# A change to a kernel

A Trainium2 kernel in raw Bass. Each change is traced through the code before it is run; then its result is given, and at the end why.

## The inputs

From the reference program:

~~~python
kernel_name = 'mk_vit_tower_cls_d1_tok_img1024_r4_9b7a0b'
~~~

The reference program's inputs, by name, type and shape:

~~~text
x: float32 [32, 3, 96, 96]
cls_tok: float32 [1, 1, 256]
L0_tok_W: float32 [768, 256]
L0_tok_b: float32 [256]
L0_tok_cls_token: float32 [1, 1, 256]
L0_tok_pos_embedding: float32 [1, 37, 256]
L0_tok_gamma: float32 [256]
L0_tok_beta: float32 [256]
L0_attn_W_in: float32 [256, 256]
L0_attn_W_k: float32 [256, 256]
L0_attn_W_v: float32 [256, 256]
L0_attn_W_q: float32 [256, 256]
L0_attn_W_beta: float32 [256, 256]
L0_attn_b_beta: float32 [8, 32]
L0_attn_W_out: float32 [256, 256]
L0_ffn_wq: float32 [256, 256]
L0_ffn_wk: float32 [256, 256]
L0_ffn_wv: float32 [256, 256]
L0_ffn_wo: float32 [256, 256]
L0_ffn_w_router: float32 [256, 8]
L0_ffn_wg: float32 [8, 256, 704]
L0_ffn_wu: float32 [8, 256, 704]
L0_ffn_wd: float32 [8, 704, 256]
L0_ffn_g1: float32 [256]
L0_ffn_g2: float32 [256]
~~~

## The kernel

This version passes the check below. Parts that the changes do not touch are left out, as marked.

~~~python
from contextlib import ExitStack
import concourse.bass as bass
from concourse import mybir
from concourse.alu_op_type import AluOpType as ALU
ACT = mybir.ActivationFunctionType
AX = mybir.AxisListType
F32 = mybir.dt.float32
BF16 = mybir.dt.bfloat16
ds = bass.ds
P = 128
IMAGES = 32
PATCHES = 36
# ... lines 13 to 20 left out
NH_CELL, NCELL = 8, 32
B4 = P // NCELL
B8 = IMAGES // B4
CHUNK = B8 * T
# ... lines 25 to 27 left out
HID = 704
# ... lines 29 to 48 left out
def tokens_stage(nc, d, ps, h_all, zT, ident, later):
    GROUP = 4
    GROUPS = PAIRS // GROUP
    with Mem(nc, "tokens") as m:
# ... lines 53 to 114 left out
        def _(dve):
# ... lines 116 to 130 left out
            def group(g, first):
# ... lines 132 to 138 left out
                for s in range(GROUP):
                    dve.tensor_scalar(n1[:, s], row(h_all, GROUP * g + s), mv[:, 0, s, 0:1], rs[:, 0, s:s + 1],
                                      ALU.subtract, ALU.mult).then_inc(n_ready, 1)
                for s in range(GROUP):
                    dve.wait_ge(n_ready, GROUP * g + s + 1)
                    dve.tensor_tensor(n2[:, s], n1[:, s], gamma[:], ALU.mult).then_inc(g_ready, 1)
# ... lines 145 to 151 left out
                for s in range(GROUP):
                    if not first:
                        dve.wait_ge(zt_done, GROUP * g + (s + 1 - GROUP))
                    dve.tensor_scalar(z[:, s], row(h_all, GROUP * g + s), mv[:, 1, s, 0:1], rs[:, 1, s:s + 1],
                                      ALU.subtract, ALU.mult).then_inc(z_ready, 1)
# ... lines 157 to 177 left out
def projections_stage(nc, d, ps, zT, wt, wts_in, kn, qn, v_rows, vrow, states):
# ... lines 179 to 187 left out
    with Mem(nc, "projections") as m:
# ... lines 189 to 211 left out
        def _(sp):
# ... lines 213 to 221 left out
            for kind, i in PLAN:
                if kind == "k":
                    turn(qn, qT, i, qc_ready, EC * (i + 1))
# ... lines 225 to 298 left out
            def keys_queries(n):
                for c in range(EC):
                    j = EC * n + c
                    act.wait_ge(q_done, j + 1)
                    act.activation(qT[:, c, cols(n)], ps[:, 2 + j % 2, 0:CHUNK], ACT.Copy, scale=0.5).then_inc(qc_ready, 1)
                for c in range(EC):
                    j = EC * n + c
                    act.wait_ge(k_done, j + 1)
                    if j >= 2:
                        act.wait_ge(n2_done, j - 1)
                    act.activation(sq[:, j % 2], ps[:, 4 + j % 2, 0:CHUNK], ACT.Square, scale=0.5).then_inc(sq_ready, 1)
                    act.activation(kT[:, c, cols(n)], ps[:, 4 + j % 2, 0:CHUNK], ACT.Copy, scale=0.5).then_inc(kc_ready, 1)
                for c in range(EC):
                    j = EC * n + c
                    act.wait_ge(n2_done, j + 1)
                    act.activation(nrm[:, c, cols(n)], ps[:, 6 + j % 2, 0:CHUNK], ACT.Sqrt).then_inc(n_ready, 1)
            for j, (n, c) in enumerate(cells):
                act.wait_ge(mm_done, j + 1)
                if j >= 2:
                    act.wait_ge(xp_ready, j - 1)
                act.activation(half[:, j % 2], ps[:, j % 2, 0:CHUNK], ACT.Tanh, scale=0.5).then_inc(th_ready, 1)
            for kind, i in PLAN:
                if kind == "k":
                    keys_queries(i)
                    continue
                for step, tile in ((squash, i), (part0, i - 1), (part1, i - 2)):
                    if 0 <= tile < TILES:
                        step(tile)
        @block.vector
        def _(dve):
            def biased(i):
                s, rows = i % RING, size(i)
                dve.wait_ge(vb_done, i + 1)
                if i >= RING:
                    dve.wait_ge(r1_ready, i - RING + 1)
                    dve.wait_ge(p0_ready, i - RING + 1)
                dve.scalar_tensor_tensor(out=vb[0:rows, s, E:], in0=ps[0:rows, i % 2, E:], scalar=0.5, in1=bb[0:rows],
                                         op0=ALU.mult, op1=ALU.add).then_inc(bx_ready, 1)
            def sigmoid(i):
                s, rows = i % RING, size(i)
                dve.wait_ge(bt_ready, i + 1)
                dve.tensor_scalar(vb[0:rows, s, E:], vb[0:rows, s, E:], 0.5, 0.5, ALU.mult, ALU.add).then_inc(b_ready, 1)
            def rest0(i):
                s, rows = i % RING, size(i)
                dve.wait_ge(p0_ready, i + 1)
                if i >= RING:
                    dve.wait_ge(p2_ready, i - RING + 1)
                dve.tensor_tensor(rest[0:rows, s], vb[0:rows, s], parts[0:rows, s, 0], ALU.subtract).then_inc(r1_ready, 1)
            def normalised(n):
                dve.wait_ge(n_ready, EC * (n + 1))
                dve.tensor_scalar(nrm[:, :, cols(n)], nrm[:, :, cols(n)], 1e-6, None, ALU.add).then_inc(e_ready, 1)
                dve.wait_ge(e_ready, n + 1)
                dve.reciprocal(nrm[:, :, cols(n)], nrm[:, :, cols(n)]).then_inc(r_ready, 1)
                dve.wait_ge(r_ready, n + 1)
                dve.wait_ge(kc_ready, EC * (n + 1))
                dve.tensor_tensor(kT[:, :, cols(n)], kT[:, :, cols(n)], nrm[:, :, cols(n)], ALU.mult
                                  ).then_inc(k_ready, 1)
            for j, (n, c) in enumerate(cells):
                dve.wait_ge(th_ready, j + 1)
                dve.scalar_tensor_tensor(out=xpT[:, c, cols(n)], in0=half[:, j % 2], scalar=1.0,
                                         in1=ps[:, j % 2, 0:CHUNK], op0=ALU.add, op1=ALU.mult).then_inc(xp_ready, 1)
            for kind, i in PLAN:
                if kind == "k":
                    normalised(i)
                    continue
                for step, tile in ((biased, i), (sigmoid, i - 1), (rest0, i - 2)):
                    if 0 <= tile < TILES:
                        step(tile)
        @block.gpsimd
        def _(pool):
            pool.memset(vrow[:].rearrange("q s b k m -> q (s b k m)"), 0.0).then_inc(zeroed, 1)
            for S in states:
                pool.memset(S[:], 0.0).then_inc(zeroed, 1)
            pool.wait_ge(zeroed, 3)
            for i in range(TILES):
                s, rows = i % RING, size(i)
                pool.wait_ge(p1_ready, i + 1)
                pool.tensor_tensor(parts[0:rows, s, 2], rest[0:rows, s], parts[0:rows, s, 1], ALU.subtract
                                   ).then_inc(p2_ready, 1)
def scan_stage(nc, d, ps, kn, qn, v_rows, o_rows, vrow, S, const, const_in):
# ... lines 379 to 384 stand in the diff
        Qb = [m.sb(f"s_times_q{a}", [P, N]) for a in range(2)]
# ... lines 386 to 394 stand in the diff
        def st(ap):
            return ap.rearrange("q (b h i) -> q b h i", b=HALF, h=NH_CELL)
        def vec(ap, t, a):
            v = ap[:].rearrange("q h (b t) -> q b h t", t=T)[:, HALF * a:HALF * a + HALF, :, ds(t, 1)]
            return v.broadcast_to([P, HALF, NH_CELL, NCELL])
        def D(a):
            return ps[:, 2 * a:2 * a + 2, :].rearrange("q n (b h i) -> q (n b) h i", h=NH_CELL, i=NCELL)
        def cycles(eng, cycle, first=4, last=LAST + 1):
            for c in range(first):
                cycle(c, c % 2)
            with eng.Fori(first // 2, LAST // 2) as i:
                for s in range(2):
                    cycle(2 * i + s, s, i)
            for c in range(2 * (LAST // 2), last + 1):
                cycle(c, c % 2)
        @block.sync
        def _(sp):
            rows = v_rows.rearrange("(g b t) (a n) -> a g b t n", g=B4, t=T, a=PARTS)
            def load(t, s):
                for a in range(PARTS):
                    sp.dma_start(vrow[B4 * a:B4 * a + B4, s].rearrange("q b k m -> q b (k m)"),
                                 rows[a][:, :, ds(t, 1), :].rearrange("g b t n -> g b (t n)")).then_inc(row_in[s], 16)
            def store(t, s):
                for k in range(4):
                    sp.dma_start(o_rows.rearrange("(g k b) t n -> k g b t n", g=B4, k=4)[k][:, :, ds(t, 1), :]
                                 .rearrange("g b t n -> g b (t n)"), obuf[4 * k:4 * k + 4, s]).then_inc(stored[s], 16)
            load(0, 0)
            load(1, 1)
            def cycle(c, s, i=None):
                if i is not None or c >= 2:
                    sp.wait_ge(o_out, c - 1)
                    store(c - 2, s)
                if i is not None or c + 2 <= LAST:
                    sp.wait_ge(v1_done, c + 1)
                    load(c + 2, s)
            cycles(sp, cycle, last=LAST + 2)
            for s in range(2):
                sp.wait_ge(stored[s], 16 * 4 * (T // 2))
        @block.gpsimd
# ... lines 434 to 444 stand in the diff
                act.wait_ge(beta_done, 2 * c + 1 + a)
# ... lines 446 to 453 stand in the diff
                    act.wait_ge(o_done[1], c - 1)
                    if i is not None or c >= 4:
                        stores = (c // 2 if i is None else i) - 1
                        act.wait_ge(stored[s], 64 * stores)
# ... lines 458 to 467 stand in the diff
            cycles(act, cycle, last=LAST + 2)
        @block.vector
        def _(dve):
            def s_kn(a, c, first):
                if not first:
                    dve.wait_ge(s_ready[a], c)
                dve.tensor_tensor(st(Pb[a][:]), st(S[a][:]), vec(kn, c, a), ALU.mult).then_inc(p_ready[a], 1)
            def s_q(a, t, first):
# ... lines 476 to 482 stand in the diff
                dve.wait_ge(u_ready[a], t + 1)
                dve.wait_ge(t_ready[a], t + 1)
                dve.tensor_tensor(Tb[a][:], ps[:, 2 * a:2 * a + 2, :].rearrange("q n x -> q (n x)"), Tb[a][:],
                                  ALU.add).then_inc(a_ready[a], 1)
            def cycle(c, s, i=None):
                front, back = i is not None or c <= LAST, i is not None or c >= 1
                if front:
                    s_kn(0, c, i is None and c == 0)
                if back:
                    s_q(0, c - 1, i is None and c == 1)
                    update(1, c - 1)
                if front:
                    update(0, c)
                    s_kn(1, c, i is None and c == 0)
                if back:
                    s_q(1, c - 1, i is None and c == 1)
            cycles(dve, cycle)
        @block.tensor
        def _(pe):
            pe.wait_ge(const_in, 48)
            def rows(kind, a, s, bank, more):
                for n in range(2):
                    b = HALF * a + 2 * n
                    mm = pe.matmul(ps[:, bank + n, :].rearrange("q (b m) -> q b m", b=2), sel[:],
                                   vrow[:, s, b:b + 2, kind, :], start=True, stop=not more)
                return mm
            def sums(a):
                for n in range(2):
                    mm = pe.matmul(ps[:, 2 * a + n, :], neg[:], Pb[a][:, 512 * n:512 * n + 512], start=False, stop=True)
                mm.then_inc(r_done[a], 1)
            def outs(a, s):
                for n in range(2):
                    k = 2 * a + n
                    mm = pe.matmul(ps[:, 6 + s, :], osel[:, k, :], Qb[a][:, 512 * n:512 * n + 512],
                                   start=(k == 0), stop=(k == 3))
                mm.then_inc(o_done[a], 1)
            def cycle(c, s, i=None):
                front, back = i is not None or c <= LAST, i is not None or c >= 1
                if front:
                    pe.wait_ge(p_ready[0], c + 1)
                    sums(0)
                    pe.wait_ge(beta_ready, 2 * c + 1)
# ... lines 525 to 530 stand in the diff
                if front:
                    if back:
                        pe.wait_ge(a_ready[1], c)
                    rows(0, 1, s, 2, True).then_inc(v1_done, 1)
                if i is not None or c < LAST:
                    passes = (c + 1) // 2 if i is None else i + s
                    pe.wait_ge(row_in[1 - s], 48 * passes + 48)
                    pe.wait_ge(a_ready[0], c + 1)
                    rows(0, 0, 1 - s, 0, True)
                    pe.wait_ge(beta_ready, 2 * c + 2)
                    rows(1, 0, 1 - s, 4, False).then_inc(beta_done, 1)
                if front:
                    pe.wait_ge(p_ready[1], c + 1)
# ... lines 544 to 549 stand in the diff
            rows(0, 0, 0, 0, True)
            cycles(pe, cycle)
def row(ap, p):
    return ap[:, ds(p, 1), :].rearrange("q a e -> q (a e)")
def ring(eng, step, count=PAIRS):
    for s in range(2):
        step(s, s, True)
    with eng.Fori(1, count // 2) as i:
        for s in range(2):
            step(2 * i + s, s, False)
def cell_output_stage(nc, d, ps, o_pad, h_all, xh_all, xnT, ident, wd, w_late, x_slots):
    GROUP = 4
    GROUPS = PAIRS // GROUP
    CT, Y, XT = 0, 2, 6
    with Mem(nc, "cell_output") as m:
        wo = m.sb("w_out_t", [P, EC, E])
        g1 = m.sb("g1_cols", [P, EC])
        o = m.sb("o_all", [P, PAIRS, E])
        th, a = m.sb("o_tanh", [P, GROUP, E]), m.sb("o_gate", [P, GROUP, E])
        cell = m.sb("cell", [P, GROUP, E])
        cellT = m.sb("cellT", [P, GROUP, E])
        stats, mv = m.sb("h1_stats", [P, GROUP, 6]), m.sb("h1_mv", [P, GROUP, 2])
        ve, sd, rs, vr, ms, rm, rr = (m.sb(n, [P, GROUP]) for n in (
            "h1_ve", "h1_sd", "h1_rs", "h1_vr", "xh_ms", "xh_rms", "xh_rrms"))
        xn = m.sb("xn", [P, GROUP, E])
        zero = m.sb("empty_slot", [P, E])
        (w_in, zeroed, zero_ready, emptied, th_ready, a_ready, c_ready, ct_done, ct_out, y_done, h_ready, st_ready,
         mv_ready, ve_ready, sd_ready, rs_ready, xh_ready, vr_ready, ms_ready, rm_ready, rr_ready, xn_ready, xt_done,
         xt_out) = (
            m.sem(n) for n in (
                "w_in", "zeroed", "zero_ready", "emptied", "th_ready", "a_ready", "c_ready", "ct_done", "ct_out",
                "y_done", "h_ready", "st_ready", "mv_ready", "ve_ready", "sd_ready", "rs_ready", "xh_ready",
                "vr_ready", "ms_ready", "rm_ready", "rr_ready", "xn_ready", "xt_done", "xt_out"))
        o_in = [m.sem("o_in_first"), m.sem("o_in_rest")]
        block = m.stack.enter_context(nc.Block())
        def bank(first_bank, s):
            return ps[:, first_bank + s % 2, 0:E]
        @block.sync
        def _(sp):
            images = o_pad.rearrange("(p k) t m -> k t p m", k=2)
            for g in range(GROUPS):
                sp.wait_ge(zeroed, g + 1)
                for k in range(2):
                    sp.dma_start(o[SLOT * k:SLOT * k + T, g * GROUP:(g + 1) * GROUP],
                                 images[k][:, g * GROUP:(g + 1) * GROUP]).then_inc(o_in[min(g, 1)], 16)
                if g == 0:
                    sp.dma_start(wo[:], d["W_out"]).then_inc(w_in, 16)
                    sp.dma_start(g1[:], d["g1"]).then_inc(w_in, 16)
            sp.dma_start(wd[:], d["wd"]).then_inc(w_late, 16)
            sp.wait_ge(zero_ready, 1)
            sp.dma_start(x_slots.rearrange("(n q) e -> q n e", q=P),
                         zero[:].rearrange("q (a e) -> q a e", a=1).broadcast_to([P, TILES, E])).then_inc(emptied, 16)
            sp.wait_ge(emptied, 16)
        @block.scalar
        def _(act):
            def tanh(g, first):
                act.wait_ge(o_in[0 if first else 1], 32 if first else 32 * (GROUPS - 1))
                for s in range(GROUP):
                    if not first:
                        act.wait_ge(a_ready, GROUP * g + (s + 1 - GROUP))
                    act.activation(th[:, s], row(o, GROUP * g + s), ACT.Tanh, scale=0.5).then_inc(th_ready, 1)
            def copy_cell(g, first):
                for s in range(GROUP):
                    act.wait_ge(ct_done, GROUP * g + s + 1)
                    if not first:
                        act.wait_ge(y_done, GROUP * g + (s + 1 - GROUP))
                    act.activation(cellT[:, s], bank(CT, s), ACT.Copy).then_inc(ct_out, 1)
            def copy_xn(g):
                for s in range(GROUP):
                    act.wait_ge(xt_done, GROUP * g + s + 1)
                    src = bank(XT, s).rearrange("q (c i t) -> q c i t", c=EC, i=2)
                    for c in range(EC):
                        cp = act.activation(pair_columns(xnT, GROUP * g + s)[:, c], src[:, c, :, 0:T], ACT.Copy,
                                            scale=g1[:, c:c + 1])
                    cp.then_inc(xt_out, 1)
            def roots(g):
                act.wait_ge(ve_ready, g + 1)
                act.activation(sd[:], ve[:], ACT.Sqrt).then_inc(sd_ready, 1)
                act.wait_ge(ms_ready, g + 1)
                act.activation(rm[:], ms[:], ACT.Sqrt).then_inc(rm_ready, 1)
            tanh(0, True)
            tanh(1, False)
# ... lines 632 to 635 left out
            with act.Fori(1, GROUPS - 1) as g:
                tanh(g + 1, False)
# ... lines 638 to 682 left out
        def _(dve):
# ... lines 684 to 689 left out
            def front(g, first):
                for s in range(GROUP):
# ... lines 692 to 694 left out
                    dve.scalar_tensor_tensor(out=a[:, s], in0=th[:, s], scalar=1.0, in1=row(o, GROUP * g + s), op0=ALU.add,
                                             op1=ALU.mult).then_inc(a_ready, 1)
                for s in range(GROUP):
                    dve.wait_ge(a_ready, GROUP * g + s + 1)
                    if not first:
                        dve.wait_ge(ct_done, GROUP * g + (s + 1 - GROUP))
                    dve.scalar_tensor_tensor(out=cell[:, s], in0=a[:, s], scalar=0.5, in1=row(o, GROUP * g + s), op0=ALU.mult,
                                             op1=ALU.mult).then_inc(c_ready, 1)
            def back(g, first):
# ... lines 704 to 718 left out
                dve.tensor_tensor(vr[:], mv[:, :, 1], rs[:], ALU.mult).then_inc(vr_ready, 1)
                dve.wait_ge(vr_ready, 2 * g + 1)
                dve.tensor_tensor(vr[:], vr[:], rs[:], ALU.mult).then_inc(vr_ready, 1)
                dve.wait_ge(vr_ready, 2 * g + 2)
                dve.tensor_scalar(ms[:], vr[:], EPS_RMS, None, ALU.add).then_inc(ms_ready, 1)
                for s in range(GROUP):
                    dve.tensor_scalar(row(xh_all, GROUP * g + s), row(h_all, GROUP * g + s), mv[:, s, 0:1],
                                      rs[:, s:s + 1], ALU.subtract, ALU.mult).then_inc(xh_ready, 1)
# ... lines 727 to 729 left out
                for s in range(GROUP):
# ... lines 731 to 733 left out
                    dve.tensor_scalar(xn[:, s], row(xh_all, GROUP * g + s), rr[:, s:s + 1], None, ALU.mult
# ... lines 735 to 742 left out
def rotary_stage(nc, d, ps, xnT, qr, kr):
    NW = CHUNK
    cells = [(n, c) for n in range(TOKENS // NW) for c in range(EC)]
    with Mem(nc, "rotary") as m:
# ... lines 747 to 770 left out
        def _(dve):
# ... lines 772 to 774 left out
            for j, (n, c) in enumerate(cells):
# ... lines 776 to 778 left out
                for k in range(2):
                    for t, table, bank, ready in ((t1, cos, k, t1_ready), (t2, sin, 2 + k, t2_ready)):
                        dve.tensor_tensor(t[:, j % 2, k].rearrange("q (a t) -> q a t", t=T),
                                          ps[:, 4 * (j % 2) + bank, 0:NW].rearrange("q (a t) -> q a t", t=T),
                                          tab(table), ALU.mult).then_inc(ready, 1)
# ... lines 784 to 792 left out
def attention_stage(nc, d, ps, xnT, qr, kr, h_all, xh_all, ss, ident):
    W = HG * T
    with Mem(nc, "attention") as m:
# ... lines 796 to 810 left out
        (c_in, zeroed, x_ready, q_ready, k_ready, v_done, v_out, s_done, sc_ready, mx_ready, sub_ready, p_ready,
         sum_ready, ri_ready, pt_done, pt_out, pv_done, at_ready, at_done, at_out, wo_done, hh_ready, r_ready,
         ss_ready) = (m.sem(n) for n in (
            "c_in", "zeroed", "x_ready", "q_ready", "k_ready", "v_done", "v_out", "s_done", "sc_ready", "mx_ready",
            "sub_ready", "p_ready", "sum_ready", "ri_ready", "pt_done", "pt_out", "pv_done", "at_ready", "at_done",
# ... lines 816 to 818 left out
        def cycles(eng, cycle):
            for c in range(4):
                cycle(c, c % 2, False)
            with eng.Fori(2, PAIRS // 2) as i:
                for s in range(2):
                    cycle(2 * i + s, s, True)
            cycle(PAIRS, 0, False)
            cycle(PAIRS + 1, 1, False)
# ... lines 827 to 833 left out
        def _(pool):
# ... lines 835 to 838 left out
            def prepare(p, s, first):
# ... lines 840 to 846 left out
                pool.tensor_copy(q[:, s].rearrange("q c (i t) -> q c i t", i=2)[:, :, :, 0:T], pair_columns(qr, p)).then_inc(q_ready, 1)
                for c in range(EC):
                    for k in range(2):
                        keys = kr[:, c, ds(2 * T * p + T * k, T)].rearrange("q (a t) -> q a t", a=1)
                        mask = hmask[:].rearrange("q (h a) -> q h a", a=1)
                        mul = pool.tensor_tensor(km[:, s, c, k], keys.broadcast_to([P, HG, T]),
                                                 mask.broadcast_to([P, HG, T]), ALU.mult)
# ... lines 854 to 856 left out
        def _(pe):
            pe.wait_ge(c_in, 64)
            def cycle(c, s, loop):
# ... lines 860 to 866 left out
                if has(c, loop, 1):
                    pe.wait_ge(p_ready, c)
# ... lines 869 to 874 left out
                if has(c, loop, 0):
# ... lines 876 to 883 left out
                    pe.wait_ge(q_ready, c + 1)
# ... lines 885 to 910 left out
            cycles(pe, cycle)
        @block.scalar
        def _(act):
            def cycle(c, s, loop):
# ... lines 915 to 923 left out
                if has(c, loop, 0):
# ... lines 925 to 938 left out
                    act.activation(pr[:, s, :, 0:T], sc[:, s], ACT.Exp, scale=float(DH) ** -0.5).then_inc(p_ready, 1)
# ... lines 940 to 945 left out
            cycles(act, cycle)
            act.wait_ge(ss_ready, PAIRS)
        @block.vector
        def _(dve):
# ... lines 950 to 954 left out
            def cycle(c, s, loop):
                if has(c, loop, 1):
                    dve.wait_ge(p_ready, c)
# ... lines 958 to 962 left out
                if has(c, loop, 0):
                    dve.wait_ge(s_done, c + 1)
                    if loop or c > 1:
                        dve.wait_ge(p_ready, c - 1)
# ... lines 967 to 975 left out
                if has(c, loop, 1):
# ... lines 977 to 980 left out
                    dve.tensor_tensor(at[:, 1 - s].rearrange("q (h e) -> q h e", e=DH),
                                      ps[:, PV, 0:E].rearrange("q (h e) -> q h e", e=DH),
                                      per_head(ri, 1 - s, DH), ALU.mult).then_inc(at_ready, 1)
# ... lines 984 to 989 left out
            cycles(dve, cycle)
            dve.wait_ge(r_ready, PAIRS)
def router_stage(nc, d, ps, h_all, xh_all, ss, wg, wu, w_in, slot_hi, slot_lo, w_hi, w_lo, tile_expert, x_slots, ident):
    with Mem(nc, "router") as m:
# ... lines 994 to 1004 left out
        before, allones = m.sb("rows_before", [P, P]), m.sb("all_ones", [P, P])
        valid, off = m.sb("valid_rows", [P, 1]), m.sb("off_slots", [P, 1])
        starts, index = m.sb("tile_starts", [P, TOKENS // P + 1]), m.sb("tile_index", [P, TILES])
        cnt, end, first = (m.sb(n, [P, EXPERTS]) for n in ("tiles_of", "tile_end", "first_slot"))
# ... lines 1009 to 1069 left out
        def _(dve):
# ... lines 1071 to 1076 left out
            dve.tensor_scalar(ms[:], ss[:], 1.0 / E, EPS_RMS, ALU.mult, ALU.add).then_inc(ms_ready, 1)
# ... lines 1078 to 1081 left out
            def scaled(p, s, first):
                if not first:
                    dve.wait_ge(xt_done, p - 1)
                dve.scalar_tensor_tensor(out=xf[:, s], in0=row(xh_all, p), scalar=rr[:, ds(p, 1)], in1=g2[:],
                                         op0=ALU.mult, op1=ALU.mult).then_inc(xf_ready, 1)
            def logits(p, s):
                dve.tensor_scalar(row(xh_all, p), xf[:, s], 1.0, None, ALU.mult).then_inc(xs_ready, 1)
                dve.wait_ge(l_done, p + 1)
                dve.tensor_scalar(row(lg, p), ps[:, 2 + s, 0:EXPERTS], 1.0, None, ALU.mult).then_inc(l_ready, 1)
# ... lines 1091 to 1113 left out
            then(dve.tensor_tensor(pb[:], pb[:], each(red[:, 2]), ALU.mult))
# ... lines 1115 to 1123 left out
            then(dve.tensor_scalar(chosen[:], chosen[:], valid[:, 0:1], None, ALU.mult))
# ... lines 1125 to 1127 left out
            then(dve.tensor_tensor(comb[:], pb[:], chosen[:], ALU.mult))
            then(dve.tensor_tensor(comb[:], comb[:], each(red[:, 0]), ALU.mult))
# ... lines 1130 to 1132 left out
            for e in range(EXPERTS):
                then(dve.tensor_tensor_scan(inc[:, :, e], ones_row[:], totals[:, :, e], 0.0, ALU.mult, ALU.add))
# ... lines 1135 to 1139 left out
            then(dve.tensor_tensor_scan(end[:], ones_row[:, 0:EXPERTS], cnt[:], 0.0, ALU.mult, ALU.add))
            then(dve.tensor_tensor(first[:], end[:], cnt[:], ALU.subtract))
            then(dve.tensor_scalar(first[:], first[:], float(P), None, ALU.mult))
# ... lines 1143 to 1146 left out
            then(dve.scalar_tensor_tensor(out=t0[:], in0=pos[:], scalar=1.0, in1=chosen[:], op0=ALU.add, op1=ALU.mult))
            then(dve.tensor_reduce(hi[:, 0], t0[:], AX.X, ALU.max))
            then(dve.tensor_scalar(hi[:, 0], hi[:, 0], 1.0, None, ALU.subtract))
            then(dve.tensor_scalar(t1[:], pos[:], -1.0, float(TILES * P), ALU.mult, ALU.add))
            then(dve.tensor_tensor(t1[:], t1[:], chosen[:], ALU.mult))
            then(dve.tensor_reduce(lo[:, 0], t1[:], AX.X, ALU.max))
            then(dve.tensor_scalar(lo[:, 0], lo[:, 0], -1.0, float(TILES * P), ALU.mult, ALU.add))
# ... lines 1154 to 1156 left out
            for f, i32, w in ((hi, slot_hi, w_hi), (lo, slot_lo, w_lo)):
                then(dve.tensor_tensor(t0[:], pos[:], each(f[:, 0]), ALU.is_equal))
                then(dve.tensor_tensor(t0[:], t0[:], comb[:], ALU.mult))
# ... lines 1160 to 1167 left out
def experts_stage(nc, d, ps, wg, wu, wd, w_in, tile_expert, x_slots, y_slots, ident):
    HALF = HID // 2
# ... lines 1170 to 1172 left out
    with Mem(nc, "experts") as m:
# ... lines 1174 to 1182 left out
        def cycles(eng, cycle):
            for c in range(4):
                cycle(c, c % 2, False)
            with eng.Fori(2, TILES // 2 - 1) as i:
                for s in range(2):
                    cycle(2 * i + s, s, True)
            for c in range(TILES - 2, TILES + 1):
                cycle(c, c % 2, False)
# ... lines 1191 to 1193 left out
        def _(sp):
# ... lines 1195 to 1203 left out
            cycles(sp, cycle)
# ... lines 1205 to 1207 left out
        def _(pe):
# ... lines 1209 to 1215 left out
            def cycle(c, s, loop):
# ... lines 1217 to 1225 left out
                if loop or c < TILES:
                    e = expert(c)
                    pe.wait_ge(xt_out, c + 1)
                    for k in range(2):
                        for bank, w in ((G, wg), (U, wu)):
                            for i in range(EC):
                                mm = pe.matmul(ps[:, bank + k, 0:HALF], xT[:, s, i * P:(i + 1) * P],
                                               w[:, ds(e, 1), i, k * HALF:(k + 1) * HALF].rearrange("q a n -> q (a n)"),
# ... lines 1234 to 1260 left out
        def _(act):
# ... lines 1262 to 1266 left out
            def cycle(c, s, loop):
# ... lines 1268 to 1275 left out
                if loop or c < TILES:
                    for k in range(2):
# ... lines 1278 to 1280 left out
                        act.activation(g[:, s, k * HALF:(k + 1) * HALF], ps[:, G + k, 0:HALF], ACT.Silu
# ... lines 1282 to 1285 left out
            cycles(act, cycle)
        @block.vector
        def _(dve):
            def cycle(c, s, loop):
                if loop or c < TILES:
                    for k in range(2):
# ... lines 1292 to 1294 left out
                        dve.tensor_tensor(h[:, s, k * HALF:(k + 1) * HALF], ps[:, U + k, 0:HALF],
                                          g[:, s, k * HALF:(k + 1) * HALF], ALU.mult).then_inc(h_ready, 1)
# ... lines 1297 to 1318 left out
def combine_stage(nc, h_all, slot_hi, slot_lo, w_hi, w_lo, y_slots, out):
    RING = 4
    GROUP = 4
    with Mem(nc, "combine") as m:
# ... lines 1323 to 1338 left out
        def _(dve):
            dve.memset(y[:].rearrange("q k s e -> q (k s e)"), 0.0).then_inc(zeroed, 1)
            for p in range(PAIRS):
                dve.wait_ge(y_in[p % RING], 32 * (p // RING) + 32)
                for k, w in enumerate((w_hi, w_lo)):
                    if k:
                        dve.wait_ge(added[0], p + 1)
                    dve.scalar_tensor_tensor(out=h_all[:, p], in0=y[:, k, p % RING], scalar=w[:, p:p + 1],
                                             in1=h_all[:, p], op0=ALU.mult, op1=ALU.add).then_inc(added[k], 1)
# ... lines 1348 to 1356 left out
def build(nc, d, out):
# ... lines 1358 to 1361 left out
    with nc.psum_tensor("ps", [P, 8, 512], F32) as ps, Mem(nc) as m:
# ... lines 1363 to 1365 left out
        with nc.cleanup_on_exit(), Mem(nc) as cell:
            kn = cell.sb("kn", [P, NH_CELL, CHUNK])
            qn = cell.sb("qn", [P, NH_CELL, CHUNK])
# ... lines 1369 to 1373 left out
            with Mem(nc) as early:
# ... lines 1375 to 1383 left out
                projections_stage(nc, d, ps, zT, (wi, wk, wq, wvb, bb, ones), wts_in, kn, qn, v_rows, vrow, states)
            scan_stage(nc, d, ps, kn, qn, v_rows, o_rows, vrow, states, scan_const, const_in)
# ... lines 1386 to 1479 left out
~~~

## The check

Each version is built for the chip and then run in the instruction-level simulator with its race detector on. The run must end, and the outputs must be finite and agree with the reference within bounds. A version can fail by a data race, a semaphore race, a deadlock, NaN or inf, wrong values, a read of memory that it has not written, or a refusal by the build. The simulator fills memory that was never written with NaN and refuses most reads of bytes that still belong to an earlier tile.

## Change 1, to the kernel above

~~~diff
--- before.py
+++ after.py
@@ -379,6 +379,7 @@
     HALF = B8 // 2
     N = HALF * E
     LAST = T - 1
+    OWN = HALF - 1
     with Mem(nc, "scan") as m:
         sel, neg, osel = const
         Pb = [m.sb(f"s_times_kn{a}", [P, N]) for a in range(2)]
@@ -386,9 +387,10 @@
         Tb = [m.sb(f"beta_s{a}", [P, N]) for a in range(2)]
         bsb = [m.sb(f"beta_sb{a}", [P, N]) for a in range(2)]
         obuf = m.sb("o_buf", [16, 2, 2, E])
-        p_ready, r_done, u_ready, a_ready, s_ready, q_ready, o_done, t_ready = (
+        p_ready, r_done, u_ready, a_ready, s_ready, q_ready, q_last_ready, o_done, t_ready = (
             [m.sem(f"{n}{a}") for a in range(2)] for n in (
-                "p_ready", "r_done", "u_ready", "a_ready", "s_ready", "q_ready", "o_done", "t_ready"))
+                "p_ready", "r_done", "u_ready", "a_ready", "s_ready", "q_ready", "q_last_ready", "o_done",
+                "t_ready"))
         beta_done, beta_ready, v1_done, o_out = (m.sem(n) for n in ("beta_done", "beta_ready", "v1_done", "o_out"))
         row_in, stored = ([m.sem(f"{n}{s}") for s in range(2)] for n in ("row_in", "stored"))
         block = m.stack.enter_context(nc.Block())
@@ -434,11 +436,18 @@
         def _(pool):
             def cycle(c, s, i=None):
                 for a in range(2):
-                    pool.wait_ge(beta_ready, 2 * c + 1 + a)
+                    if i is not None or c <= LAST:
+                        pool.wait_ge(beta_ready, 2 * c + 1 + a)
                     if i is not None or c > 0:
                         pool.wait_ge(s_ready[a], c)
-                    pool.tensor_tensor(Tb[a][:], bsb[a][:], S[a][:], ALU.mult).then_inc(t_ready[a], 1)
-            cycles(pool, cycle, last=LAST)
+                    if i is not None or c <= LAST:
+                        pool.tensor_tensor(Tb[a][:], bsb[a][:], S[a][:], ALU.mult).then_inc(t_ready[a], 1)
+                    if i is not None or c >= 1:
+                        if i is not None or c >= 2:
+                            pool.wait_ge(o_done[a], c - 1)
+                        pool.tensor_tensor(st(Qb[a][:])[:, OWN:], st(S[a][:])[:, OWN:], vec(qn, c - 1, a)[:, OWN:],
+                                           ALU.mult).then_inc(q_last_ready[a], 1)
+            cycles(pool, cycle)
         @block.scalar
         def _(act):
             def beta_copy(a, c, first):
@@ -446,8 +455,10 @@
                 if not first:
                     act.wait_ge(t_ready[a], c)
                 act.activation(bsb[a][:], ps[:, 4:6, :].rearrange("q n x -> q (n x)"), ACT.Copy).then_inc(beta_ready, 1)
-            def tanh(a, n):
+            def tanh(a, n, first):
                 act.wait_ge(a_ready[a], n)
+                if not first:
+                    act.wait_ge(q_last_ready[a], n - 1)
                 act.activation(S[a][:], Tb[a][:], ACT.Tanh).then_inc(s_ready[a], 1)
             def cycle(c, s, i=None):
                 if i is not None or c >= 2:
@@ -458,10 +469,10 @@
                     act.activation(obuf[:, s].rearrange("q b m -> q (b m)"), ps[0:16, 6 + s, :], ACT.Copy
                                    ).then_inc(o_out, 1)
                 if i is not None or 1 <= c <= LAST + 1:
-                    tanh(1, c)
+                    tanh(1, c, i is None and c == 1)
                 if i is not None or c <= LAST:
                     beta_copy(1, c, i is None and c == 0)
-                    tanh(0, c + 1)
+                    tanh(0, c + 1, i is None and c == 0)
                 if i is not None or c < LAST:
                     beta_copy(0, c + 1, False)
             beta_copy(0, 0, True)
@@ -476,7 +487,8 @@
                 dve.wait_ge(s_ready[a], t + 1)
                 if not first:
                     dve.wait_ge(o_done[a], t)
-                dve.tensor_tensor(st(Qb[a][:]), st(S[a][:]), vec(qn, t, a), ALU.mult).then_inc(q_ready[a], 1)
+                dve.tensor_tensor(st(Qb[a][:])[:, 0:OWN], st(S[a][:])[:, 0:OWN], vec(qn, t, a)[:, 0:OWN], ALU.mult
+                                  ).then_inc(q_ready[a], 1)
             def update(a, t):
                 dve.wait_ge(r_done[a], t + 1)
                 dve.tensor_tensor(D(a), D(a), vec(kn, t, a), ALU.mult).then_inc(u_ready[a], 1)
@@ -525,6 +537,7 @@
                     rows(1, 1, s, 4, False).then_inc(beta_done, 1)
                 if back:
                     pe.wait_ge(q_ready[0], c)
+                    pe.wait_ge(q_last_ready[0], c)
                     if i is not None or c >= 3:
                         pe.wait_ge(o_out, c - 2)
                     outs(0, 1 - s)
@@ -544,6 +557,7 @@
                     sums(1)
                 if back:
                     pe.wait_ge(q_ready[1], c)
+                    pe.wait_ge(q_last_ready[1], c)
                     outs(1, 1 - s)
             pe.wait_ge(row_in[0], 48)
             rows(1, 0, 0, 4, False).then_inc(beta_done, 1)
~~~

### Trace

1. Inventory of the diff, in order.
   - Hunk 1: new constant `OWN = HALF - 1`.
   - Hunk 2: a new semaphore pair `q_last_ready0/1`.
   - Hunk 3 (Pool): the cycle runs to `LAST+1` instead of `LAST`. The `beta_ready` wait and the `Tb` multiply are guarded by `c <= LAST`. A new `tensor_tensor` writes `Qb[a]` blocks `OWN:` from `S[a]` and `qn`, waiting on `o_done[a]`.
   - Hunks 4 and 5 (ScalarE): `tanh` gains `first` and a wait on `q_last_ready[a] >= n-1`; the two call sites pass `first`.
   - Hunk 6 (VectorE): `s_q` is narrowed to blocks `0:OWN`.
   - Hunks 7 and 8 (TensorE): added waits on `q_last_ready[a] >= c` before each `outs`.

2. Shapes. `B4 = 128//32 = 4`, `B8 = 32//4 = 8`, `HALF = 4`, `OWN = 3`. One bank `ps[0:16, 6 + s, :]` holds `(b m)` with b = 2, so E = 256 and N = 1024. `st(ap)` is [128, 4, 8, 32], and `vec` broadcasts to the same shape. VectorE takes [128, 3, 8, 32], columns 0..767; Pool takes [128, 1, 8, 32], columns 768..1023. The union is the whole row and the overlap is empty. In `vec`, block 3 of half a is image slot `4a+3`, sliced on the same axis in all three operands, so the values match the old full product.

3. Legality on Pool. The new operands are `Qb`, `S` and `qn`, all made by `sb`, all in SBUF. The Trainium skill says GpSimd cannot touch PSUM, and none of these is in PSUM. The token index `ds(c-1, 1)` is a register expression inside `Fori`, in the form VectorE's `s_q` already takes, and Pool uses register slices in attention (`ds(2 * T * p + T * k, T)`). The trip range starts at c = 4, so c-1 is never negative. The partition dimension is untouched by the slicing.

4. Names. The tuple reads `..., q_ready, q_last_ready, o_done, t_ready` and the string list has nine entries in the same order, so no semaphore is swapped. The space cost is two semaphores and no SBUF.

5. Which state does Pool read at cycle c? It waits `s_ready[a] >= c`, so `S[a]` is the state after c tanh steps. The product is with `qn` token c-1. VectorE's `s_q(a, c-1)` waits `s_ready[a] >= t+1 = c` with token t = c-1: the same state and token. At c = 0 no Q is made. At c = 1 the wait is `s_ready >= 1`; at c = LAST+1 = T it is T, reading token LAST. The count of `q_last_ready[a]` after Pool cycle c is c.

6. Can tanh overwrite `S[a]` while Pool's new read is in flight? `tanh(a, n)` replaces state n-1, which Pool reads in cycle n-1, raising `q_last_ready[a]` to n-1. The added wait is exactly n-1. For n = 1 it is skipped: `tanh(1, 1)` at c = 1 and `tanh(0, 1)` at c = 0 are the flagged calls, and state 0 has no Q reader. For n = 2: wait 1. In the loop, c = 6: `tanh(1, 6)` waits 5, `tanh(0, 7)` waits 6. The last, n = T, waits T-1. Pool's `Tb` read of `S` remains ordered through `t_ready`, `a_ready`. VectorE's `s_q(a, n-2)` is still issued ahead of `update(a, n-1)`, whose `a_ready` tanh awaits; for half 1, `s_q(1, c-1)` at the end of cycle c precedes `update(1, c)` in cycle c+1. VectorE's queue is strict FIFO per the Trainium skill, and that read only got narrower.

7. Can Pool overwrite `Qb[a]` block 3 before TensorE has read it? At cycle c Pool waits `o_done[a] >= c-1`. `outs(a)` in TensorE cycle c-1 reads token c-2 and makes `o_done[a]` equal c-1, attached to its second matmul. Matmuls complete in program order, so both 512-column reads are over. For c = 1 the buffer has had no reader. The same wait orders Pool's successive writes to that block.

8. Can TensorE read `Qb[a]` too early? The n = 1 matmul takes columns 512..1023, which mixes both writers. Before `outs(0)` stand `q_ready[0] >= c` and `q_last_ready[0] >= c`; before `outs(1)` the same for index 1. Both counts equal c only after token c-1 is written by that engine. At c = 1 all 1024 columns are therefore written, so no NaN fill is read.

9. Pool neighbours. The Trainium skill warns that consecutive Pool instructions do not order different Q7 cores. The new Q instruction reads `S` and `qn`, neither written by the preceding `Tb` multiply, and `Tb` of the other half is disjoint from `Qb`. `Tb[a]` at cycle c+1 waits `s_ready[a] >= c+1`, so tanh's read of it is complete.

10. First use of `qn` on Pool. The projections code that finishes it is partly left out. Pool's first Q waits `s_ready[a] >= 1`, which follows tanh, `a_ready`, and `update(a, 0)` on VectorE, which already read `qn` and `kn` safely in this stage; so Pool's read falls behind the same stage boundary.

11. Deadlock, middle cycle c. Pool's Q0 needs `s_ready[0] >= c` (ScalarE cycle c-1) and `o_done[0] >= c-1` (TensorE cycle c-1). TensorE's `outs(0)` of cycle c needs that Q0: no circle. Pool's half 1 needs `beta_ready >= 2c+2`, from `beta_copy(1, c)`, which needs `rows(1, 1, ...)` printed before `outs(0)`, and `tanh(1, c)`, which needs `a_ready[1] >= c` and `q_last_ready[1] >= c-1` from Pool cycle c-1. `update(1, c-1)` needs `t_ready[1] >= c`, also Pool cycle c-1, and `r_done[1] >= c` from TensorE cycle c-1. Pool's Q1 at c needs `o_done[1] >= c-1`, the end of TensorE cycle c-1. `tanh(0, c+1)` needs Q0 of cycle c, whose needs are all earlier. ScalarE opens cycle c with `o_done[1] >= c-1`, which needs Q1 of Pool cycle c-1, fed by `tanh(1, c-1)` and `beta_copy(1, c-1)` from ScalarE cycle c-1. Every edge goes backwards.

12. First and last trips. c = 0: Pool waits beta 1 then 2, writes both `Tb`, no Q. c = T: TensorE waits `q_last_ready[0] >= T`. Pool skips beta (its total is 2T, so 2T+1 would never come; the guard closes that) and waits `s_ready[0] >= T` from `tanh(0, T)` at ScalarE c = LAST. For half 1, `tanh(1, T)` at ScalarE c = T needs `update(1, LAST)`, which VectorE runs in its cycle T. `o_done[a] >= LAST` comes from TensorE cycle LAST. Pool ends with `q_last_ready = T`, meeting the final waits. Loop trips have c at most `2*(LAST//2)-1`, below LAST, so unguarded branches are right there.

13. Semaphore races. Each `q_last_ready[a]` has one incrementing engine, one step per cycle, and only `wait_ge`. The moved waits add readers to `o_done` and `s_ready`, not incrementers.

14. Weighing. No open fault remains. The riskiest new access is Pool's late read of `S[a]` against the next tanh, closed by `act.wait_ge(q_last_ready[a], n - 1)`; next is the block-3 write, closed by `pool.wait_ge(o_done[a], c - 1)`. The remaining doubt is the builder's treatment of slicing a broadcast register-indexed operand. The forecast is a pass.

Verdict before the run: it passes the check (chance of passing: 91 in 100).

### Result

The version passed the check.

## Why change 1 passed

A near version failed with a data race:

~~~text
RaceCondition: Single-core race (core 0)
WRITE(state0) without proper synchronization with prior op READ(state0) which is Pool instruction #22, but this WRITE is only synchronized with Pool instructions through #21.
Prior Instruction I-1334 :  PL TensorTensor out=[dt.float32@s_times_q0_set+768:[[1024, 128], [1, 256]]] in=[dt.float32@state0_set+768:[[1024, 128], [1, 256]], dt.float32@qn_set+114:[[2432, 128], [304, 8], [0, 32]]] op=AluOpType.mult  update:S[scan_q_ready0]++1
[cut]
~~~

From that version to this one (the hunks that bear on the fault; 3 others are left out):

~~~diff
--- before.py
+++ after.py
@@ -446,5 +447,5 @@
                             pool.wait_ge(o_done[a], c - 1)
                         pool.tensor_tensor(st(Qb[a][:])[:, OWN:], st(S[a][:])[:, OWN:], vec(qn, c - 1, a)[:, OWN:],
-                                           ALU.mult).then_inc(q_ready[a], 1)
+                                           ALU.mult).then_inc(q_last_ready[a], 1)
             cycles(pool, cycle)
         @block.scalar
@@ -455,6 +456,8 @@
                     act.wait_ge(t_ready[a], c)
                 act.activation(bsb[a][:], ps[:, 4:6, :].rearrange("q n x -> q (n x)"), ACT.Copy).then_inc(beta_ready, 1)
-            def tanh(a, n):
+            def tanh(a, n, first):
                 act.wait_ge(a_ready[a], n)
+                if not first:
+                    act.wait_ge(q_last_ready[a], n - 1)
                 act.activation(S[a][:], Tb[a][:], ACT.Tanh).then_inc(s_ready[a], 1)
             def cycle(c, s, i=None):
@@ -467,8 +470,8 @@
                                    ).then_inc(o_out, 1)
                 if i is not None or 1 <= c <= LAST + 1:
-                    tanh(1, c)
+                    tanh(1, c, i is None and c == 1)
                 if i is not None or c <= LAST:
                     beta_copy(1, c, i is None and c == 0)
-                    tanh(0, c + 1)
+                    tanh(0, c + 1, i is None and c == 0)
                 if i is not None or c < LAST:
                     beta_copy(0, c + 1, False)
~~~

The easiest break is Pool's new read of `S[a]`, which nothing in the older chain covers. The next `tanh` overwrites `S[a]` after `a_ready[a]`. That count follows `t_ready[a]`, which Pool raises on the `Tb` multiply issued just before the new product. The chain therefore covers the multiply and stops one Pool instruction short. `act.wait_ge(q_last_ready[a], n - 1)` adds that last instruction.

The near version lacked this wait, and its product raised the shared `q_ready[a]`. Its message names the unprotected read: Pool instruction #22, reading `state0` from column 768 and `qn` from offset 114. Rows of 304 over 8 images give 38 tokens, and 114 = 3 * 38, so this is block 3, token 0: half 0 in Pool cycle 1. The write was "only synchronized with Pool instructions through #21", likely the `Tb` multiply. The part of the message shown does not print the writer; it is likely `tanh(0, 2)`, which now waits for `q_last_ready[0] >= 1`.

The deciding rule is in the message: a write must be ordered after the prior read. The code supplies that order with a count that only Pool raises. On the chip (not run), engines meet only at semaphores, so the near version's overwrite would be a real hazard.

The trace in hindsight. The forecast was right. Step 6 decided it: state n-1 is read in Pool cycle n-1, `tanh(a, n)` waits for n-1, and n = 1 has no earlier product.

Step 10 is false in "`update(a, 0)` on VectorE, which already read `qn` and `kn` safely". `update` multiplies by `vec(kn, t, a)` and does not touch `qn`; VectorE's first `qn` read is `s_q(0, 0)` in cycle 1, after `update(0, 0)` in cycle 0. The ordering of `qn` rested on the stage boundary, whose lines are left out.

The result settles the builder doubt about slicing the broadcast operand, and the simulator found no race on `qn`.

To carry over. When part of a read moves to another engine, check that the buffer's next writer waits, directly or through other engines, on a count raised by that read itself, by a later compute instruction on the same engine or by a drain there after the read, or that a draining barrier stands between the two; a count raised by an earlier instruction on the same engine does not cover it.
